# A change to a kernel

A Trainium2 kernel in raw Bass. Each change is traced through the code before it is run; then its result is given, and at the end why.

## The inputs

From the reference program:

~~~python
kernel_name = 'mk_decoder_postln_d1_seqx_r4_9a6dfa'
~~~

The reference program's inputs, by name, type and shape:

~~~text
x: float32 [16, 256, 512]
ctx_2048: float32 [16, 256, 512]
L0_attn_Wq: float32 [512, 512]
L0_attn_bq: float32 [512]
L0_attn_Bq: float32 [16, 512]
L0_attn_Aq: float32 [512, 16]
L0_attn_Wk: float32 [512, 512]
L0_attn_bk: float32 [512]
L0_attn_Bk: float32 [16, 512]
L0_attn_Ak: float32 [512, 16]
L0_attn_Wv: float32 [512, 512]
L0_attn_bv: float32 [512]
L0_attn_Bv: float32 [16, 512]
L0_attn_Av: float32 [512, 16]
L0_attn_Wo: float32 [512, 512]
L0_attn_bo: float32 [512]
L0_attn_Bo: float32 [16, 512]
L0_attn_Ao: float32 [512, 16]
L0_xattn_decay: float32 [1, 16, 1]
L0_ffn_w1: float32 [2048, 512]
L0_ffn_b1: float32 [2048]
L0_ffn_ln_g: float32 [2048]
L0_ffn_ln_b: float32 [2048]
L0_ffn_w2: float32 [512, 2048]
L0_ffn_b2: float32 [512]
~~~

## The kernel

This version passes the check below. Parts that the changes do not touch are left out, as marked.

~~~python
from contextlib import ExitStack
import numpy as np
import concourse.bass as bass
from concourse import mybir
F32 = mybir.dt.float32
F32R = mybir.dt.float32r
BF16 = mybir.dt.bfloat16
FP8 = mybir.dt.float8e4
ACT = mybir.ActivationFunctionType
ALU = mybir.AluOpType
AX_X = mybir.AxisListType.X
P = 128
NB = 16
T = 256
NT = T // P
D = 512
KC = D // P
HEADS = 16
HD = D // HEADS
GH = P // HD
NG = HEADS // GH
RANK = 16
LORA_SCALE = 8.0 / RANK
SM_SCALE = float(HD) ** -0.5
INNER = 2048
FC = INNER // P
FW = 512
NF = INNER // FW
# ... lines 29 to 33 left out
VAR_LIMIT = float(np.finfo(np.float32).max) / D * SCAN_SCALE * SCAN_SCALE
ROUND = 12582912.0
NPART = 3
NROW = NPART * NPART
NROWS = 3
LAST_LAG = 3
def decoder_kernel(nc, x, xT, ctxT, W, Bm, At, bq, bk, bv, bo, decay, w1T, b1, ln_g, ln_b, w2T, b2, out):
    b1_scratch = nc.dram_tensor("b1_scratch", (NPART, INNER), BF16, kind="Internal").ap()
    with ExitStack() as ctx:
        def sb(name, shape, dt):
            return ctx.enter_context(nc.sbuf_tensor(name, shape, dt))
        w_hi = {n: sb(f"w{n}_hi", [P, KC, D], F32R) for n in "qkvo"}
        w_lo = {n: sb(f"w{n}_lo", [P, KC, D], F32R) for n in "qkvo"}
        w1 = sb("w1", [P, KC, INNER], FP8)
        w2 = sb("w2", [P, FC, D], FP8)
        g_tile = sb("g_tile", [P, INNER], F32)
        b_tile = sb("b_tile", [P, INNER], F32)
        b1_rows = sb("b1_rows", [NROW, INNER], BF16)
        bo_tile = sb("bo_tile", [P, D], F32)
        b2_tile = sb("b2_tile", [P, D], F32)
        ident = sb("ident", [P, P], F32)
        ident_bf = sb("ident_bf", [P, P], BF16)
        bias_qk = sb("bias_qk", [P, 2, KC], F32)
        bv_col = sb("bv_col", [P, KC], F32)
        decay_col = sb("decay_col", [P, KC], F32)
        ones = sb("ones", [P, HD], F32)
        neg_half = sb("neg_half", [P, 1], F32)
        neg_round = sb("neg_round", [P, 1], F32)
        w_abs = sb("w_abs", [P, 8], F32)
        w_sum = sb("w_sum", [P, 2], F32)
        w_mean = sb("w_mean", [P, 2], F32)
        w_scale = sb("w_scale", [P, 2], F32)
        xT_in = sb("xT_in", [P, KC, T], F32)
        xT_hi = sb("xT_hi", [P, KC, T], F32R)
        xT_lo = sb("xT_lo", [P, KC, T], F32R)
        qk_parts = [sb(f"qk_parts{i}", [P, 4, T], F32R) for i in range(2)]
        v_sb = [sb(f"v_sb{i}", [P, NT, D], F32) for i in range(2)]
        neg_max = sb("neg_max", [P, GH, NT], F32)
        shift = sb("shift", [P, NT, GH, HD], F32R)
        shift_rows = sb("shift_rows", [P, T], F32R)
        ones_r = sb("ones_r", [P, P], F32R)
        probs = sb("probs", [P, NT, GH, T], F32)
        attn = sb("attn", [P, T], F32)
        attn_hi = sb("attn_hi", [P, KC, T], F32R)
        attn_lo = sb("attn_lo", [P, KC, T], F32R)
        rows = [sb(f"rows{i}", [P, NT, D], F32) for i in range(NROWS)]
        ctx_sb = sb("ctx_sb", [P, KC, T], F32)
# ... lines 81 to 84 left out
        x_round = sb("x_round", [P, D], F32)
        x_q = sb("x_q", [P, NT, D], BF16)
        inv_parts = sb("inv_parts", [P, NT, NROW + 1], BF16)
        xqT = sb("xqT", [P, NT, KC, P], BF16)
        invT = sb("invT", [NROW, NT, P], BF16)
        h = [sb(f"h{i}", [P, INNER], F32) for i in range(2 * NT)]
        hq = sb("hq", [P, INNER], BF16)
        hqT = sb("hqT", [P, FC, P], BF16)
        junk = sb("junk", [P, INNER], BF16)
        junk_x = sb("junk_x", [P, D], BF16)
        fz = sb("fz", [P, NT, 12], F32)
        fs = sb("fs", [P, NT, 8], F32)
        wave = ctx.enter_context(nc.psum_tensor("wave", [P, GH, FW], F32))
        bank = [wave[:, i, :] for i in range(GH)]
        bank += [ctx.enter_context(nc.psum_tensor(f"bank{i}", [P, FW], F32))[:, :] for i in range(GH, 8)]
# ... lines 100 to 103 left out
        u_const = sem("u_const")
        u_gain = sem("u_gain")
        u_w = {n: sem(f"u_w{n}") for n in "qkvo"}
        u_lora = sem("u_lora")
# ... lines 108 to 111 left out
        u_lo = sem("u_lo")
        u_fold = sem("u_fold")
        u_bo = sem("u_bo")
        u_b1 = sem("u_b1")
        u_b1_out = sem("u_b1_out")
        u_b1_in = sem("u_b1_in")
        u_ffw = [sem(f"u_ffw{i}") for i in range(2 * NT)]
        u_abs = sem("u_abs")
        u_tot = sem("u_tot")
        u_scale = sem("u_scale")
        u_mul = sem("u_mul")
        u_tern = sem("u_tern")
        PE, AC, DV, PO, SP = "pe", "act", "dve", "pool", "sp"
        table = [
# ... lines 126 to 128 left out
            (AC, "probs_ready", 8), (AC, "v_stored", 2), (AC, "x_hi", 1), (AC, "qk_hi", 8),
# ... lines 130 to 133 left out
            (DV, "qk_lo", 8), (DV, "max_done", 4), (DV, "shift_split", 8), (DV, "attn_done", 8),
            (DV, "scan_done", 5), (DV, "ln1", 8), (DV, "ln2", 10), (DV, "x_quant", 16),
# ... lines 136 to 140 left out
            (SP, "xT_loaded", 16), (SP, "x_loaded", 16), (SP, "ctx_loaded", 16), (SP, "out_stored", 32),
        ]
        per = {n: k for _, n, k in table}
        S = {n: sem(n) for _, n, _ in table}
        def wait(eng, name, b, k):
            if b * per[name] + k > 0:
                eng.wait_ge(S[name], b * per[name] + k)
# ... lines 148 to 156 left out
        users = [("y", 0, 3, "ln3", 1), ("o", 0, 1, "ln1", 1), ("o", 1, 1, "ln1", 4),
                 ("h", 2, 3, "hqT_stored", 3), ("h", 3, 3, "hqT_stored", 4), ("y", 1, 3, "ln3", 5),
                 ("r", 0, 1, "ln2", 1), ("r", 1, 1, "ln2", 4), ("v", 0, -1, "v_stored", 1),
                 ("v", 1, -1, "v_stored", 2), ("x", 0, 1, "xqT_stored", 2), ("x", 1, 1, "xqT_stored", 4),
                 ("h", 0, 2, "hqT_stored", 1), ("h", 1, 2, "hqT_stored", 2)]
        users += [("f", u, 1, "silu_done", u + 1) for u in range(8)]
        bank_no = {u[:2]: 6 + i % 2 for i, u in enumerate(users)}
        def bank_of(name, index):
            return bank[bank_no[name, index]]
        X_MAX, X_AX, X_INV, X_SC, X_MUL, X_DEQ, X_IDEQ, X_R1, X_R2, X_SS, X_MS, X_RMS = range(12)
        Z_MAX, Z_AX, Z_INV, Z_SC, Z_MUL, Z_DEQ, Z_RMS = range(7)
        H_SUM, H_NMEAN, H_VS, H_VE, H_RSTD, H_NB, H_ZSS, H_ZMS = range(8)
        def lora(m):
            t = (*rows, ctx_sb)[m][0:RANK, :, :].rearrange("p a b -> p (a b)")
            return t[:, 0:D], t[:, D:2 * D]
        staged = {n: h[i][:, :] for i, n in enumerate("qkvo")}
        def flat(t):
            return t.rearrange("p a b -> p (a b)")
        def merge_bank(m, kc):
            return bank[(4 if m == 1 else 0) + kc]
# ... lines 177 to 216 stand in the diff
                             x_q[:, 0, k * FC:(k + 1) * FC]).then_inc(u_b1_out, 16)
# ... lines 218 to 224 stand in the diff
            def load_ctx(b):
                wait(sp, "rT_ready", b - 1, 2)
                if b == 0:
                    sp.wait_ge(u_merge, 4)
                sp.dma_start(ctx_sb[:, :, :], ctxT[b]).then_inc(S["ctx_loaded"], 16)
            def load_rows(b):
                wait(sp, "out_stored", b - NROWS, 32)
                sp.dma_start(rows_of(b)[:, :, :],
                             x[b].rearrange("(q p) d -> p q d", p=P)).then_inc(S["x_loaded"], 16)
            def store_out(b, q):
                wait(sp, "ln3", b, 4 * (q + 1))
                sp.dma_start(out[b, q * P:(q + 1) * P, :], rows_of(b)[:, q, :]).then_inc(S["out_stored"], 16)
            def body(j):
                if alive(j, -1):
                    load_xT(j + 1)
                if alive(j, 3):
                    store_out(j - 3, 0)
# ... lines 242 to 249 stand in the diff
                    if alive(j, 3):
# ... lines 251 to 259 stand in the diff
        def _(po):
            po.memset(ident[:, :], 0.0).then_inc(u_pool, 1)
            po.memset(ones[:, :], 1.0).then_inc(u_pool, 1)
            po.memset(neg_half[:, :], -0.5).then_inc(u_pool, 1)
            po.memset(attn[:, :], 1.0).then_inc(u_pool, 1)
            po.memset(neg_round[:, :], -ROUND).then_inc(u_pool, 1)
            po.wait_ge(u_pool, 1)
            po.affine_select(out=ident[:, :], in_=ident[:, :], compare_op=ALU.not_equal, fill=1.0, base=0,
                             pattern=[[-1, P]], channel_multiplier=1).then_inc(u_pool, 1)
            po.wait_ge(u_pool, 6)
            po.tensor_copy(ident_bf[:, :], ident[:, :]).then_inc(u_pool, 1)
            po.tensor_copy(ones_r[:, :], attn[:, 0:P]).then_inc(u_pool, 1)
            po.wait_ge(u_pool, 8)
            po.memset(attn[:, :], 0.0).then_inc(u_pool, 1)
            po.wait_ge(u_pool, 9)
            po.tensor_copy(flat(shift[:, :, :, :].rearrange("p t j r -> p t (j r)")),
                           attn[:, :]).then_inc(u_pool, 1)
            def x_lo(b):
# ... lines 278 to 280 left out
                po.tensor_tensor(flat(xT_lo[:, :, :]), flat(xT_in[:, :, :]), flat(xT_hi[:, :, :].bitcast(F32)),
                                 ALU.subtract).then_inc(S["x_lo"], 1)
            def attn_split(b, c):
# ... lines 284 to 286 left out
                po.tensor_scalar(attn_hi[:, c, :], attn[:, :], 1.0, 0.0, ALU.mult,
                                 ALU.add).then_inc(S["attn_split"], 1)
# ... lines 289 to 291 left out
            def inverse_std(name, ln, b, q, k):
                wait(po, f"ln{ln}", b, k)
                r = rstd[:, ln - 1, q, :]
                po.tensor_scalar(r[:, 0:1], mean_var[:, ln - 1, q, 1:2], 1.0,
                                 SCAN_EPS if ln == 2 else EPS, ALU.mult, ALU.add).then_inc(S[name], 1)
                wait(po, name, b, 2 * q + 1)
                po.tensor_tensor(r[:, 1:2], r[:, 0:1], neg_half[:, :], ALU.pow).then_inc(S[name], 1)
            def res1(b):
                wait(po, "x_loaded", b, 16)
                for q in range(NT):
                    po.tensor_tensor(rows_of(b)[:, q, :], rows_of(b)[:, q, :], bo_tile[:, :],
                                     ALU.add).then_inc(S["res1"], 1)
            def res2(b):
                wait(po, "x_squared", b, 2)
                for q in range(NT):
                    wait(po, "x_quant", b, 13 + 2 * q)
                    po.tensor_tensor(rows_of(b)[:, q, :], rows_of(b)[:, q, :], b2_tile[:, :],
                                     ALU.add).then_inc(S["res2"], 1)
            def x_rms(b):
                wait(po, "x_squared", b, 2)
                wait(po, "x_quant", b - 1, 5)
                po.tensor_scalar(qx[:, X_MS, :], qx[:, X_SS, :], 1.0 / D, EPS, ALU.mult,
                                 ALU.add).then_inc(S["x_rms"], 1)
# ... lines 315 to 318 left out
            def neg_mean(b, q):
                wait(po, "gelu_done", b, q + 1)
                po.tensor_scalar(fs[:, q, H_NMEAN:H_NMEAN + 1], fs[:, q, H_SUM:H_SUM + 1], -1.0 / INNER, 0.0,
                                 ALU.mult, ALU.add).then_inc(S["h_stat"], 1)
            def h_rstd(b, q):
                f = fs[:, q, :]
                wait(po, "h_var", b, q + 1)
                po.tensor_scalar(f[:, H_VE:H_VE + 1], f[:, H_VS:H_VS + 1], 1.0 / INNER, EPS, ALU.mult,
                                 ALU.add).then_inc(S["h_stat"], 1)
# ... lines 328 to 331 left out
                po.tensor_tensor(f[:, H_NB:H_NB + 1], f[:, H_NMEAN:H_NMEAN + 1], f[:, H_RSTD:H_RSTD + 1],
                                 ALU.mult).then_inc(S["h_stat"], 1)
            def g_mul(b, q):
                wait(po, "h_normed", b, q + 1)
                po.tensor_tensor(h_of(b, q)[:, :], h_of(b, q)[:, :], g_tile[:, :], ALU.mult).then_inc(S["g_mul"], 1)
            def z_rms(b, q):
# ... lines 338 to 340 left out
                po.tensor_scalar(f[:, H_ZMS:H_ZMS + 1], f[:, H_ZSS:H_ZSS + 1], 1.0 / INNER, EPS, ALU.mult,
                                 ALU.add).then_inc(S["z_rms"], 1)
# ... lines 343 to 347 left out
            po.wait_ge(u_bo, 1)
            po.wait_ge(u_const, 16 * 10)
# ... lines 350 to 391 left out
        def _(ac):
            def weight_hi(m, n):
                ac.wait_ge(u_merged, KC * (m + 1))
                ac.activation(flat(w_hi[n][:, :, :]), staged[n], ACT.Identity).then_inc(u_hi, 1)
# ... lines 396 to 401 left out
            def x_hi(b):
                wait(ac, "xT_loaded", b, 16)
                wait(ac, "qk_ready", b - 1, 4)
                wait(ac, "v_ready", b - 1, 2)
                ac.activation(flat(xT_hi[:, :, :]), flat(xT_in[:, :, :]), ACT.Identity).then_inc(S["x_hi"], 1)
            def qk_hi(b, c):
                wait(ac, "qk_ready", b, c + 1)
                wait(ac, "shifted_ready", b, c - 1)
                for i in range(2):
                    ac.activation(qk_parts[c % 2][:, 1 + i, :], bank[5][:, i * T:(i + 1) * T], ACT.Identity,
                                  bias=bias_qk[:, i, c:c + 1]).then_inc(S["qk_hi"], 1)
            def shiftT(b, c):
                wait(ac, "shiftT_ready", b, c + 1)
                wait(ac, "shifted_ready", b, c)
                ac.activation(shift_rows[:, :], bank[0][:, 0:T], ACT.Identity).then_inc(S["shiftT_stored"], 1)
            def v_store(b, q):
                wait(ac, "pv_ready", b - 2, 4)
                wait(ac, "v_ready", b, q + 1)
                ac.activation(v_sb[b % 2][:, q, :], bank_of("v", q), ACT.Identity).then_inc(S["v_stored"], 1)
            def ctx_square(b):
                wait(ac, "ctx_loaded", b, 16)
                ac.activation(flat(ctx_sb[:, :, :]), flat(ctx_sb[:, :, :]), ACT.Square,
# ... lines 424 to 431 left out
            def xqT_store(b, q):
# ... lines 433 to 435 left out
                ac.activation(xqT[:, q, :, :].rearrange("p a b -> p (a b)"), t[:, 0:D],
                              ACT.Identity).then_inc(S["xqT_stored"], 1)
                ac.activation(invT[:, q, :], t[0:NROW, D:D + P], ACT.Identity).then_inc(S["xqT_stored"], 1)
# ... lines 439 to 467 left out
                else:
                    wait(ac, "z_squared", b, 1)
                ac.activation(junk[:, :], h_of(b, q)[:, :], ACT.Square,
                              accum_out=fs[:, q, H_ZSS:H_ZSS + 1]).then_inc(S["z_squared"], 1)
            def hqT_store(b, q):
                wait(ac, "y_ready", b, q)
                for half in range(2):
                    n = 2 * q + half
                    wait(ac, "hT_ready", b, n + 1)
                    ac.activation(hqT[:, half * 8:half * 8 + 8, :].rearrange("p a b -> p (a b)"),
                                  bank_of("h", n).bitcast(BF16), ACT.Identity).then_inc(S["hqT_stored"], 1)
            def ternary_store(n):
                dst = w1[:, n, :] if n < 4 else flat(w2[:, 4 * (n - 4):4 * (n - 3), :])
                ac.wait_ge(u_mul, 2 * n + 2)
                ac.activation(dst, h[n % 4][:, :], ACT.Identity, bias=neg_round[:, :],
                              saturate=False).then_inc(u_tern, 1)
            def weight_sums(n):
                ac.wait_ge(u_ffw[n % 4], 16 * (n // 4 + 1))
# ... lines 486 to 491 stand in the diff
            ac.wait_ge(u_const, 16 * 10)
            qk_hi(0, 0)
            qk_hi(0, 1)
            weight_hi(3, "o")
            v_store(0, 0)
            v_store(0, 1)
            shiftT(0, 0)
            def body(j):
                if alive(j, 0):
                    probs_of(j, 0)
                if alive(j, 2):
                    h_var(j - 2, 0)
                if alive(j, 0):
# ... lines 505 to 516 stand in the diff
                    qk_hi(j, 3)
                if alive(j, -1):
                    x_hi(j + 1)
                if alive(j, 3):
# ... lines 521 to 532 stand in the diff
                if alive(j, -1):
                    qk_hi(j + 1, 0)
                if alive(j, 2):
                    h_norm(j - 2, 1)
                if alive(j, -1):
# ... lines 538 to 549 stand in the diff
                if alive(j, -1):
                    v_store(j + 1, 1)
                if alive(j, 1):
                    x_square(j - 1)
                if alive(j, 0):
                    probs_of(j, 3)
                if alive(j, -1):
                    qk_hi(j + 1, 1)
                if alive(j, 2):
                    z_square(j - 2, 1)
                if alive(j, 1):
                    xqT_store(j - 1, 0)
# ... lines 562 to 573 stand in the diff
                if alive(j, -1):
                    shiftT(j + 1, 0)
                if alive(j, 1):
                    silu(j - 1, 1)
                    gelu(j - 1, 0)
                    gelu(j - 1, 1)
            batches(body)
        @block.vector
        def _(dv):
            def merge(m, n):
                dv.wait_ge(u_w[n], 16)
                dv.wait_ge(u_merge, m + 1)
                for kc in range(KC):
# ... lines 587 to 597 stand in the diff
                                 op=ALU.max, negate=True).then_inc(S["max_done"], 1)
            def shift_split(b, c):
                maxes = neg_max[:, :, :].rearrange("p j t -> p t j")
                wait(dv, "max_done", b, c + 1)
                wait(dv, "shiftT_ready", b, c)
                dv.tensor_copy(shift[:, :, :, 0], maxes).then_inc(S["shift_split"], 1)
                wait(dv, "shift_split", b, 2 * c + 1)
                dv.tensor_tensor(shift[:, :, :, 1], maxes, shift[:, :, :, 0].bitcast(F32),
                                 ALU.subtract).then_inc(S["shift_split"], 1)
            def qk_lo(b, c):
                wait(dv, "qk_hi", b, 2 * (c + 1))
                for i in range(2):
                    parts = qk_parts[c % 2]
                    dv.scalar_tensor_tensor(parts[:, 3 * i, :], bank[5][:, i * T:(i + 1) * T],
                                            bias_qk[:, i, c:c + 1], parts[:, 1 + i, :].bitcast(F32), ALU.add,
                                            ALU.subtract).then_inc(S["qk_lo"], 1)
            def attn_norm(b, c):
                wait(dv, "pv_ready", b, c + 1)
                wait(dv, "attn_done", b, 2 * c)
                wait(dv, "attn_split", b, 2 * c)
                dv.reciprocal(attn[:, :], bank[4][:, T:2 * T]).then_inc(S["attn_done"], 1)
                wait(dv, "attn_done", b, 2 * c + 1)
                dv.tensor_tensor(attn[:, :], bank[4][:, 0:T], attn[:, :], ALU.mult).then_inc(S["attn_done"], 1)
            def scan(b):
                wait(dv, "ctx_squared", b, 1)
                for c in range(KC):
                    dv.tensor_tensor_scan(ctx_sb[:, c, :], decay_col[:, c:c + 1].to_broadcast([P, T]),
                                          ctx_sb[:, c, :], 0.0, ALU.mult, ALU.add).then_inc(S["scan_done"], 1)
                wait(dv, "scan_done", b, KC)
                dv.tensor_scalar(flat(ctx_sb[:, :, :]), flat(ctx_sb[:, :, :]), STATE_MAX, -STATE_MAX, ALU.min,
# ... lines 628 to 634 left out
            def normalise(ln, b, q, x_rows):
                r = rstd[:, ln - 1, q, 1:2]
                wait(dv, f"rstd{ln}", b, 2 * (q + 1))
                if ln == 2:
                    dv.scalar_tensor_tensor(r, mean_var[:, ln - 1, q, 1:2], VAR_LIMIT, r, ALU.is_le,
                                            ALU.mult).then_inc(S["ln2"], 1)
                    wait(dv, "ln2", b, 7 + 2 * q)
                dv.tensor_scalar(x_rows[:, q, :], x_rows[:, q, :], mean_var[:, ln - 1, q, 0:1], r, ALU.subtract,
                                 ALU.mult).then_inc(S[f"ln{ln}"], 1)
            def layernorm1_sum(b, q):
                wait(dv, "o_ready", b, q + 1)
                wait(dv, "res1", b, q + 1)
                dv.tensor_tensor(rows_of(b)[:, q, :], bank_of("o", q), rows_of(b)[:, q, :],
                                 ALU.add).then_inc(S["ln1"], 1)
                statistics(1, b, q, 3 * q + 1, rows_of(b)[:, q, :])
            def layernorm2_sum(b, q):
                wait(dv, "rT_ready", b, q + 1)
                wait(dv, "ln1", b, 7 + q)
                dv.scalar_tensor_tensor(rows_of(b)[:, q, :], bank_of("r", q), SCAN_SCALE, rows_of(b)[:, q, :],
                                        ALU.add, ALU.mult).then_inc(S["ln2"], 1)
                statistics(2, b, q, 3 * q + 1, rows_of(b)[:, q, :])
            def quantise_x(b):
# ... lines 657 to 666 left out
                done(dv.tensor_reduce(f(X_MAX), rows_of(b)[:, :, :], axis=AX_X, op=ALU.max,
                                      apply_absolute_value=True))
                wait(dv, "x_rms", b, 2)
                done(dv.tensor_tensor(f(X_AX), f(X_MAX), f(X_RMS), ALU.mult))
                done(dv.tensor_scalar(f(X_INV), f(X_AX), 1e-5, 1.0 / QMAX, ALU.max, ALU.mult))
                done(dv.reciprocal(f(X_SC), f(X_INV)))
                done(dv.tensor_tensor(f(X_MUL), f(X_SC), f(X_RMS), ALU.mult))
                done(dv.tensor_scalar(f(X_DEQ), f(X_INV), w_mean[:, 0:1], None, ALU.mult))
                done(dv.reciprocal(f(X_IDEQ), f(X_DEQ)))
                left = f(X_IDEQ)
                for k in range(NPART):
                    part = inv_parts[:, :, NPART * k:NPART * (k + 1)]
                    done(dv.tensor_copy(part, left.unsqueeze(2).to_broadcast([P, NT, NPART])))
                    if k < NPART - 1:
                        rest = f((X_R1, X_R2)[k])
                        done(dv.tensor_tensor(rest, left, inv_parts[:, :, NPART * k], ALU.subtract))
                        left = rest
                for q in range(NT):
                    done(dv.tensor_scalar(x_round[:, :], rows_of(b)[:, q, :], qx[:, X_MUL, q:q + 1], ROUND,
                                          ALU.mult, ALU.add))
                    done(dv.tensor_scalar(x_q[:, q, :], x_round[:, :], ROUND + QMAX, ROUND, ALU.min, ALU.subtract))
            def z_add(b, q):
                wait(dv, "g_mul", b, q + 1)
                dv.tensor_tensor(h_of(b, q)[:, :], h_of(b, q)[:, :], b_tile[:, :], ALU.add).then_inc(S["z_added"], 1)
                wait(dv, "z_added", b, 2 * q + 1)
                dv.tensor_reduce(fz[:, q, Z_MAX:Z_MAX + 1], h_of(b, q)[:, :], axis=AX_X, op=ALU.max,
                                 apply_absolute_value=True).then_inc(S["z_added"], 1)
            def quantise_z(b, q):
# ... lines 695 to 700 left out
                    wait(dv, "z_quant", b, step[0])
                wait(dv, "z_added", b, 2 * (q + 1))
                wait(dv, "z_rms", b, 2 * (q + 1))
                done(dv.tensor_tensor(f(Z_AX), f(Z_MAX), f(Z_RMS), ALU.mult))
                done(dv.tensor_scalar(f(Z_INV), f(Z_AX), 1e-5, 1.0 / QMAX, ALU.max, ALU.mult))
                done(dv.reciprocal(f(Z_SC), f(Z_INV)))
                done(dv.tensor_tensor(f(Z_MUL), f(Z_SC), f(Z_RMS), ALU.mult))
                wait(dv, "ln3", b - 1, 4 * q + 1)
                done(dv.tensor_scalar(f(Z_DEQ), f(Z_INV), w_mean[:, 1:2], None, ALU.mult))
                wait(dv, "z_squared", b, q + 1)
                done(dv.tensor_scalar(h_of(b, q)[:, :], h_of(b, q)[:, :], f(Z_MUL), ROUND, ALU.mult, ALU.add))
                wait(dv, "hT_ready", b, 2 * q)
                done(dv.tensor_scalar(hq[:, :], h_of(b, q)[:, :], ROUND + QMAX, ROUND, ALU.min, ALU.subtract))
            def layernorm3_sum(b, q):
                wait(dv, "y_ready", b, q + 1)
                wait(dv, "res2", b, q + 1)
                dv.scalar_tensor_tensor(rows_of(b)[:, q, :], bank_of("y", q), fz[:, q, Z_DEQ:Z_DEQ + 1],
                                        rows_of(b)[:, q, :], ALU.mult, ALU.add).then_inc(S["ln3"], 1)
# ... lines 719 to 746 stand in the diff
            dv.wait_ge(u_b1, 1)
            dv.tensor_tensor(b1_r1, b1_col, b1_p[0], ALU.subtract).then_inc(u_b1, 1)
            dv.wait_ge(u_b1, 2)
            dv.tensor_copy(b1_p[1], b1_r1).then_inc(u_b1, 1)
            dv.wait_ge(u_b1, 3)
# ... lines 752 to 763 stand in the diff
                    qk_lo(j, 2)
                if alive(j, 1):
# ... lines 766 to 774 stand in the diff
                    attn_norm(j, 0)
                if alive(j, 1):
                    layernorm1_sum(j - 1, 1)
                if alive(j, 0):
                    qk_lo(j, 3)
# ... lines 780 to 792 stand in the diff
                    layernorm3_sum(j - 3, 1)
                if alive(j, 1):
                    layernorm2_sum(j - 1, 0)
# ... lines 796 to 804 stand in the diff
                if alive(j, 3):
                    normalise(3, j - 3, 1, rows_of(j - 3))
                if alive(j, 0):
                    attn_norm(j, 2)
                if alive(j, 1):
                    normalise(2, j - 1, 0, rows_of(j - 1))
                    normalise(2, j - 1, 1, rows_of(j - 1))
                if alive(j, 2):
                    z_add(j - 2, 1)
# ... lines 814 to 822 stand in the diff
                if alive(j, 0):
                    attn_norm(j, 3)
                if alive(j, -1):
                    qk_lo(j + 1, 1)
                if alive(j, 2):
                    quantise_z(j - 2, 1)
                if alive(j, 0):
                    scan(j)
            batches(body)
        @block.tensor
        def _(pe):
            pe.wait_ge(u_lora, 16 * 8)
            def lora_product(m):
                lora_B, lora_A = lora(m)
                if m >= 2:
                    pe.wait_ge(u_merged, KC * m if m == 3 else KC)
                for kc in range(KC):
                    last = pe.matmul(merge_bank(m, kc)[:, :], lora_B[:, kc * P:(kc + 1) * P], lora_A,
# ... lines 841 to 844 left out
            def split_product(psum, terms):
                pairs = [p for lh, ll, rh, rl in terms for p in ((lh, rh), (lh, rl), (ll, rh))]
                for i, (lhsT, rhs) in enumerate(pairs):
                    last = pe.matmul(psum, lhsT, rhs, start=(i == 0), stop=(i == len(pairs) - 1))
                return last
            def qk(b, c):
                wait(pe, "x_lo", b, 1)
                wait(pe, "qk_lo", b, 2 * c)
                for i, n in enumerate("qk"):
                    last = split_product(
                        bank[5][:, i * T:(i + 1) * T],
                        [(w_hi[n][:, kc, c * P:(c + 1) * P], w_lo[n][:, kc, c * P:(c + 1) * P],
                          xT_hi[:, kc, :], xT_lo[:, kc, :]) for kc in range(KC)])
                last.then_inc(S["qk_ready"], 1)
            def scores(b, c):
                wait(pe, "qk_lo", b, 2 * (c + 1))
                wait(pe, "probs_ready", b, 2 * c)
                parts = qk_parts[c % 2]
                for qt in range(NT):
                    for i, (qp, kp) in enumerate(((0, 2), (1, 2), (1, 3))):
                        for head in range(GH):
                            at = slice(head * HD, (head + 1) * HD)
                            last = pe.matmul(bank[head][:, qt * T:(qt + 1) * T],
# ... lines 868 to 870 left out
            def shiftT(b, c):
                wait(pe, "shift_split", b, 2 * (c + 1))
                for qt in range(NT):
                    last = pe.transpose(bank[0][:, qt * P:(qt + 1) * P],
                                        shift[:, qt, :, :].rearrange("p j r -> p (j r)").bitcast(F32), ident[:, :])
                last.then_inc(S["shiftT_ready"], 1)
            def shifted(b, c):
                wait(pe, "shiftT_stored", b, c + 1)
                parts = qk_parts[c % 2]
                for kt in range(NT):
                    ks = slice(kt * P, (kt + 1) * P)
                    for i, (qp, kp) in enumerate(((0, 2), (1, 2), (1, 3), (None, None))):
                        for head in range(GH):
                            at = slice(head * HD, (head + 1) * HD)
                            keys = ones_r[at, :] if kp is None else parts[at, kp, ks]
                            queries = shift_rows[at, :] if qp is None else parts[at, qp, :]
                            last = pe.matmul(bank[head][:, kt * T:(kt + 1) * T], keys, queries,
                                             start=(i == 0), stop=(i == 3))
                last.then_inc(S["shifted_ready"], 1)
            def weighted(b, c):
                wait(pe, "attn_done", b, 2 * c)
                wait(pe, "v_stored", b, 2)
                wait(pe, "probs_ready", b, 2 * (c + 1))
                for kt in range(NT):
                    for i in range(GH):
                        ch = (GH * c + i) * HD
                        pe.matmul(bank[4][i * HD:(i + 1) * HD, 0:T], v_sb[b % 2][:, kt, ch:ch + HD], probs[:, kt, i, :],
                                  start=(kt == 0), stop=(kt == NT - 1))
                for kt in range(NT):
                    for i in range(GH):
                        last = pe.matmul(bank[4][i * HD:(i + 1) * HD, T:2 * T], ones[:, :], probs[:, kt, i, :],
                                         start=(kt == 0), stop=(kt == NT - 1))
                last.then_inc(S["pv_ready"], 1)
            def take(j, name, index, needs, b, k):
# ... lines 905 to 914 left out
                return bank[where]
            def v(j, q):
                p = take(j, "v", q, "x_lo", j + 1, 1)
                split_product(p[:, :], [(xT_hi[:, kc, q * P:(q + 1) * P], xT_lo[:, kc, q * P:(q + 1) * P],
                                         w_hi["v"][:, kc, :], w_lo["v"][:, kc, :])
                                        for kc in range(KC)]).then_inc(S["v_ready"], 1)
            def o(j, q):
                p = take(j, "o", q, "attn_split", j - 1, 8)
                split_product(p[:, :], [(attn_hi[:, kc, q * P:(q + 1) * P], attn_lo[:, kc, q * P:(q + 1) * P],
                                         w_hi["o"][:, kc, :], w_lo["o"][:, kc, :])
                                        for kc in range(KC)]).then_inc(S["o_ready"], 1)
            def r(j, q):
                p = take(j, "r", q, "scan_done", j - 1, 5)
                for kc in range(KC):
                    last = pe.transpose(p[:, kc * P:(kc + 1) * P], ctx_sb[:, kc, q * P:(q + 1) * P], ident[:, :])
                last.then_inc(S["rT_ready"], 1)
            def xq(j, q):
                p = take(j, "x", q, "x_quant", j - 1, 14 + 2 * q)[:, :].bitcast(BF16)
                for kc in range(KC):
                    pe.transpose(p[:, kc * P:(kc + 1) * P], x_q[:, q, kc * P:(kc + 1) * P], ident_bf[:, :])
                pe.transpose(p[0:NROW, D:D + P], inv_parts[:, q, 0:NROW], ident_bf[:, :]).then_inc(S["xT_ready"], 1)
            def f(j, u):
                q, n = divmod(u, NF)
                p = take(j, "f", u, "xqT_stored", j - 1, 2 * (q + 1))
                for kc in range(KC):
                    pe.matmul(p[:, :], xqT[:, q, kc, :], w1[:, kc, n * FW:(n + 1) * FW], start=(kc == 0), stop=False)
                pe.matmul(p[:, :], invT[:, q, :], b1_rows[:, n * FW:(n + 1) * FW], start=False,
                          stop=True).then_inc(S["f_ready"], 1)
            def hT(j, n):
                q = n // 2
                p = take(j, "h", n, "z_quant", j - 2 - q, 7 * (q + 1))[:, :].bitcast(BF16)
                for i in range(8):
                    k = 8 * (n % 2) + i
                    last = pe.transpose(p[:, i * P:(i + 1) * P], hq[:, k * P:(k + 1) * P], ident_bf[:, :])
                last.then_inc(S["hT_ready"], 1)
            def y(j, q):
                p = take(j, "y", q, "hqT_stored", j - 3, 2 * (q + 1))
# ... lines 952 to 957 stand in the diff
            lora_product(3)
            pe.wait_ge(u_const, 16 * 10)
            pe.wait_ge(u_merged, KC * 4)
            for kc in range(KC):
                last = pe.matmul(bank[4][:, :], bv_col[:, kc:kc + 1].to_broadcast([P, P]),
                                 staged["o"][:, kc * D:(kc + 1) * D], start=(kc == 0), stop=(kc == KC - 1))
            last.then_inc(u_fold, 1)
            pe.wait_ge(u_pool, 10)
            scores(0, 0)
            v(-1, 0)
            v(-1, 1)
            shiftT(0, 0)
            pe.wait_ge(u_bo, 1)
# ... lines 971 to 982 stand in the diff
                    o(j, 0)
                if alive(j, 0):
                    qk(j, 2)
                    scores(j, 1)
                    weighted(j, 0)
                if alive(j, 1):
                    o(j, 1)
                if alive(j, 0):
                    shiftT(j, 1)
                if alive(j, 3):
                    hT(j, 2)
                    hT(j, 3)
                if alive(j, 0):
                    shifted(j, 1)
# ... lines 997 to 1002 stand in the diff
                    shiftT(j, 2)
                if alive(j, 1):
                    r(j, 0)
                    r(j, 1)
                if alive(j, 0):
                    shifted(j, 2)
                if alive(j, -1):
                    qk(j + 1, 0)
                if alive(j, 0):
                    scores(j, 3)
                    weighted(j, 2)
                if alive(j, -1):
                    v(j, 0)
                if alive(j, 0):
                    shiftT(j, 3)
                if alive(j, -1):
                    v(j, 1)
                if alive(j, 0):
# ... lines 1021 to 1032 left out
                if j == 1:
                    pe.wait_ge(u_tern, 8)
                    pe.wait_ge(u_b1_in, 16 * NPART)
# ... lines 1036 to 1046 left out
def kernel(**inputs):
# ... lines 1048 to 1053 left out
    def channels_first(v):
        return v.reshape(NB, T, KC, P).transpose(0, 3, 2, 1)
    put("x", a["x"])
    put("xT", channels_first(a["x"]))
    put("ctxT", channels_first(a["ctx_2048"]))
    for n in "qkvo":
        put(f"W{n}", a[f"L0_attn_W{n}"].T.reshape(KC, P, D).transpose(1, 0, 2))
        put(f"B{n}", a[f"L0_attn_B{n}"])
        put(f"A{n}", a[f"L0_attn_A{n}"].T)
    for n in "qkv":
        put(f"b{n}", a[f"L0_attn_b{n}"].reshape(KC, P).T)
    put("bo", a["L0_attn_bo"].reshape(1, D))
    put("decay", a["L0_xattn_decay"].reshape(NG, GH).T)
    put("w1T", a["L0_ffn_w1"].T.reshape(KC, P, INNER).transpose(1, 0, 2))
    put("w2T", a["L0_ffn_w2"].T.reshape(FC, P, D).transpose(1, 0, 2))
    put("b1", a["L0_ffn_b1"].reshape(P, FC))
    put("ln_g", a["L0_ffn_ln_g"].reshape(1, INNER))
    put("ln_b", a["L0_ffn_ln_b"].reshape(1, INNER))
    put("b2", a["L0_ffn_b2"].reshape(1, D))
# ... lines 1073 to 1075 left out
    out = nc.dram_tensor("out", (NB, T, D), F32, kind="ExternalOutput").ap()
    decoder_kernel(nc, ap["x"], ap["xT"], ap["ctxT"], {n: ap[f"W{n}"] for n in "qkvo"},
                   {n: ap[f"B{n}"] for n in "qkvo"}, {n: ap[f"A{n}"] for n in "qkvo"},
                   ap["bq"], ap["bk"], ap["bv"], ap["bo"], ap["decay"], ap["w1T"], ap["b1"],
                   ap["ln_g"], ap["ln_b"], ap["w2T"], ap["b2"], out)
    res = run_bass_kernel_spmd(nc, [arrays], core_ids=[0])
    return res.results[0]["out"]
~~~

## The check

Each version is built for the chip and then run in the instruction-level simulator with its race detector on. The run must end, and the outputs must be finite and agree with the reference within bounds. A version can fail by a data race, a semaphore race, a deadlock, NaN or inf, wrong values, a read of memory that it has not written, or a refusal by the build. The simulator fills memory that was never written with NaN and refuses most reads of bytes that still belong to an earlier tile.

## Change 1, to the kernel above

~~~diff
--- before.py
+++ after.py
@@ -177,40 +177,19 @@
         block = ctx.enter_context(nc.Block())
         @block.sync
         def _(sp):
-            for m, n in enumerate("qkvo"):
+            for n in "qkvo":
                 sp.dma_start(staged[n], flat(W[n])).then_inc(u_w[n], 16)
-                if n == "q":
-                    for r in range(4):
-                        lora_B, lora_A = lora(r)
-                        sp.dma_start(lora_B, Bm["qkvo"[r]]).then_inc(u_lora, 16)
-                        sp.dma_start(lora_A, At["qkvo"[r]]).then_inc(u_lora, 16)
-                    sp.dma_start(xT_in[:, :, :], xT[0]).then_inc(S["xT_loaded"], 16)
-                    sp.dma_start(bias_qk[:, 0, :], bq).then_inc(u_const, 16)
-                    sp.dma_start(bias_qk[:, 1, :], bk).then_inc(u_const, 16)
-                    sp.dma_start(bv_col[:, :], bv).then_inc(u_const, 16)
-                    for r in range(GH):
-                        sp.dma_start(decay_col[r * HD:(r + 1) * HD, :],
-                                     decay[r:r + 1, :].to_broadcast([HD, KC])).then_inc(u_const, 16)
-                    sp.dma_start(bo_tile[:, :], bo.to_broadcast([P, D])).then_inc(u_const, 16)
-                    sp.dma_start(b2_tile[:, :], b2.to_broadcast([P, D])).then_inc(u_const, 16)
-                    sp.dma_start(x_round[:, 0:FC], b1).then_inc(u_const, 16)
-            def ffn_chunk(i):
-                n = i % 8
-                src = w1T[:, n, :] if n < 4 else flat(w2T[:, 4 * (n - 4):4 * (n - 3), :])
-                if i < 3:
-                    sp.wait_ge(u_lo, i + 1)
-                elif i == 3:
-                    sp.wait_ge(u_lo, 4)
-                    sp.wait_ge(u_bo, 1)
-                elif i < 12:
-                    sp.wait_ge(u_abs, i - 3)
-                else:
-                    sp.wait_ge(u_tern, i - 11)
-                sp.dma_start(h[i % 4][:, :], src).then_inc(u_ffw[i % 4], 16)
+            sp.dma_start(bias_qk[:, 0, :], bq).then_inc(u_const, 16)
+            sp.dma_start(bias_qk[:, 1, :], bk).then_inc(u_const, 16)
+            sp.dma_start(bv_col[:, :], bv).then_inc(u_const, 16)
+            for r in range(GH):
+                sp.dma_start(decay_col[r * HD:(r + 1) * HD, :],
+                             decay[r:r + 1, :].to_broadcast([HD, KC])).then_inc(u_const, 16)
+            sp.dma_start(bo_tile[:, :], bo.to_broadcast([P, D])).then_inc(u_const, 16)
+            sp.dma_start(b2_tile[:, :], b2.to_broadcast([P, D])).then_inc(u_const, 16)
+            sp.dma_start(x_round[:, 0:FC], b1).then_inc(u_const, 16)
             sp.dma_start(g_tile[:, :], ln_g.to_broadcast([P, INNER])).then_inc(u_gain, 16)
             sp.dma_start(b_tile[:, :], ln_b.to_broadcast([P, INNER])).then_inc(u_gain, 16)
-            for i in range(3):
-                ffn_chunk(i)
             sp.wait_ge(u_b1, 5)
             for k in range(NPART):
                 sp.dma_start(b1_scratch[k].rearrange("(p f) -> p f", p=P),
@@ -218,7 +197,18 @@
             sp.wait_ge(u_b1_out, 16 * NPART)
             for k in range(NPART):
                 sp.dma_start(b1_rows[k * NPART:(k + 1) * NPART, :], b1_scratch).then_inc(u_b1_in, 16)
-            ffn_chunk(3)
+            def ffn_chunk(n):
+                src = w1T[:, n, :] if n < 4 else flat(w2T[:, 4 * (n - 4):4 * (n - 3), :])
+                if n < 3:
+                    sp.wait_ge(u_lo, n + 1)
+                elif n == 3:
+                    sp.wait_ge(u_lo, 4)
+                    sp.wait_ge(u_bo, 1)
+                else:
+                    sp.wait_ge(u_tern, n - 3)
+                sp.dma_start(h[n % 4][:, :], src).then_inc(u_ffw[n % 4], 16)
+            for n in range(4):
+                ffn_chunk(n)
             def load_xT(b):
                 wait(sp, "x_lo", b - 1, 1)
                 sp.dma_start(xT_in[:, :, :], xT[b]).then_inc(S["xT_loaded"], 16)
@@ -242,8 +232,8 @@
                 if j == 0:
                     load_ctx(0)
                     load_rows(0)
-                    for i in range(4, 12):
-                        ffn_chunk(i)
+                    for n in range(4, 8):
+                        ffn_chunk(n)
                 else:
                     if alive(j, 0):
                         load_ctx(j)
@@ -251,9 +241,6 @@
                         store_out(j - 3, 1)
                     if alive(j, 0):
                         load_rows(j)
-                if j == 1:
-                    for i in range(12, 16):
-                        ffn_chunk(i)
             batches(body)
             wait(sp, "out_stored", NB - 1, 32)
         @block.gpsimd
@@ -486,6 +473,11 @@
                 if n:
                     ac.wait_ge(u_abs, n)
                 ac.activation(junk[:, :], h[n % 4][:, :], ACT.Abs, accum_out=w_abs[:, n:n + 1]).then_inc(u_abs, 1)
+            for r in range(4):
+                lora_B, lora_A = lora(r)
+                ac.dma_start(lora_B, Bm["qkvo"[r]]).then_inc(u_lora, 16)
+                ac.dma_start(lora_A, At["qkvo"[r]]).then_inc(u_lora, 16)
+            ac.dma_start(xT_in[:, :, :], xT[0]).then_inc(S["xT_loaded"], 16)
             x_hi(0)
             for m, n in enumerate("qkv"):
                 weight_hi(m, n)
@@ -505,12 +497,9 @@
                     qk_hi(j, 2)
                 if alive(j, 2):
                     h_norm(j - 2, 0)
-                if j == 0:
-                    weight_sums(0)
-                    weight_sums(1)
-                if j == 1:
-                    ternary_store(0)
-                    ternary_store(1)
+                if j < 2:
+                    weight_sums(4 * j + 0)
+                    weight_sums(4 * j + 1)
                 if alive(j, 0):
                     shiftT(j, 1)
                     probs_of(j, 1)
@@ -521,12 +510,9 @@
                     hqT_store(j - 3, 1)
                 if alive(j, 2):
                     h_var(j - 2, 1)
-                if j == 0:
-                    weight_sums(2)
-                    weight_sums(3)
-                if j == 1:
-                    ternary_store(2)
-                    ternary_store(3)
+                if j < 2:
+                    weight_sums(4 * j + 2)
+                    weight_sums(4 * j + 3)
                 if alive(j, 0):
                     shiftT(j, 2)
                     probs_of(j, 2)
@@ -538,12 +524,9 @@
                     v_store(j + 1, 0)
                 if alive(j, 2):
                     z_square(j - 2, 0)
-                if j == 0:
-                    weight_sums(4)
-                    weight_sums(5)
-                if j == 1:
-                    ternary_store(4)
-                    ternary_store(5)
+                if j < 2:
+                    ternary_store(4 * j + 0)
+                    ternary_store(4 * j + 1)
                 if alive(j, 0):
                     shiftT(j, 3)
                     ctx_square(j)
@@ -562,12 +545,10 @@
                     xqT_store(j - 1, 1)
                 if alive(j, 2):
                     hqT_store(j - 2, 0)
-                if j == 0:
-                    weight_sums(6)
-                    weight_sums(7)
+                if j < 2:
+                    ternary_store(4 * j + 2)
+                    ternary_store(4 * j + 3)
                 if j == 1:
-                    ternary_store(6)
-                    ternary_store(7)
                     ac.wait_ge(u_tern, 8)
                 if alive(j, 1):
                     silu(j - 1, 0)
@@ -587,11 +568,10 @@
                     w = staged[n][:, kc * D:(kc + 1) * D]
                     dv.scalar_tensor_tensor(w, merge_bank(m, kc)[:, :], LORA_SCALE, w, ALU.mult,
                                             ALU.add).then_inc(u_merged, 1)
+            def weight_lo(m, n):
                 dv.wait_ge(u_hi, m + 1)
                 dv.tensor_tensor(flat(w_lo[n][:, :, :]), staged[n], flat(w_hi[n][:, :, :].bitcast(F32)),
                                  ALU.subtract).then_inc(u_lo, 1)
-            for m, n in enumerate("qkv"):
-                merge(m, n)
             def maxima(b, c):
                 wait(dv, "scores_ready", b, c + 1)
                 dv.tensor_reduce(neg_max[:, :, :], wave[:, :, :].rearrange("p j (t k) -> p j t k", t=NT), axis=AX_X,
@@ -719,28 +699,22 @@
                 statistics(3, b, q, 4 * q + 1, rows_of(b)[:, q, :])
             def ternary(n):
                 w = h[n % 4][:, :]
-                dv.wait_ge(u_ffw[n % 4], 16 * (2 + n // 4 + 1))
-                dv.tensor_scalar(w, w, w_scale[:, n // 4:n // 4 + 1], ROUND, ALU.mult, ALU.add).then_inc(u_mul, 1)
+                g = n // 4
+                dv.tensor_scalar(w, w, w_scale[:, g:g + 1], ROUND, ALU.mult, ALU.add).then_inc(u_mul, 1)
                 dv.wait_ge(u_mul, 2 * n + 1)
                 dv.tensor_scalar(w, w, ROUND + 1.0, ROUND - 1.0, ALU.min, ALU.max).then_inc(u_mul, 1)
-            def weight_scales():
+            def weight_scale(g):
                 dv.wait_ge(u_gain, 16 * 2)
-                dv.wait_ge(u_abs, 8)
-                dv.tensor_reduce(w_sum[:, :], w_abs[:, :].rearrange("p (a b) -> p a b", a=2), axis=AX_X,
+                dv.wait_ge(u_abs, 4 * (g + 1))
+                dv.tensor_reduce(w_sum[:, g:g + 1], w_abs[:, 4 * g:4 * g + 4], axis=AX_X,
                                  op=ALU.add).then_inc(u_scale, 1)
-                dv.wait_ge(u_tot, 1)
-                dv.tensor_scalar(w_mean[:, :], bank[6][:, 0:2], 1.0 / (D * INNER), 1e-5, ALU.mult,
+                dv.wait_ge(u_tot, g + 1)
+                dv.tensor_scalar(w_mean[:, g:g + 1], bank[7][:, 0:1], 1.0 / (D * INNER), 1e-5, ALU.mult,
                                  ALU.max).then_inc(u_scale, 1)
-                dv.wait_ge(u_scale, 2)
-                dv.reciprocal(w_scale[:, :], w_mean[:, :]).then_inc(u_scale, 1)
-                dv.wait_ge(u_scale, 3)
-                dv.wait_ge(u_b1_out, 16 * NPART)
-            qk_lo(0, 0)
-            qk_lo(0, 1)
-            merge(3, "o")
+                dv.wait_ge(u_scale, 3 * g + 2)
+                dv.reciprocal(w_scale[:, g:g + 1], w_mean[:, g:g + 1]).then_inc(u_scale, 1)
+                dv.wait_ge(u_scale, 3 * (g + 1))
             dv.wait_ge(u_const, 16 * 10)
-            dv.wait_ge(u_fold, 1)
-            dv.tensor_tensor(bo_tile[:, :], bank[4][:, :], bo_tile[:, :], ALU.add).then_inc(u_bo, 1)
             b1_col, b1_r1, b1_r2 = (x_round[:, k * FC:(k + 1) * FC] for k in range(3))
             b1_p = [x_q[:, 0, k * FC:(k + 1) * FC] for k in range(3)]
             dv.tensor_copy(b1_p[0], b1_col).then_inc(u_b1, 1)
@@ -752,12 +726,22 @@
             dv.tensor_tensor(b1_r2, b1_r1, b1_p[1], ALU.subtract).then_inc(u_b1, 1)
             dv.wait_ge(u_b1, 4)
             dv.tensor_copy(b1_p[2], b1_r2).then_inc(u_b1, 1)
+            merge(0, "q")
+            merge(1, "k")
+            weight_lo(0, "q")
+            weight_lo(1, "k")
+            merge(2, "v")
+            qk_lo(0, 0)
+            weight_lo(2, "v")
+            merge(3, "o")
+            qk_lo(0, 1)
+            weight_lo(3, "o")
+            dv.wait_ge(u_fold, 1)
+            dv.tensor_tensor(bo_tile[:, :], bank[4][:, :], bo_tile[:, :], ALU.add).then_inc(u_bo, 1)
             dv.wait_ge(u_pool, 10)
             maxima(0, 0)
             shift_split(0, 0)
             def body(j):
-                if j == 1:
-                    weight_scales()
                 if alive(j, 3):
                     layernorm3_sum(j - 3, 0)
                 if alive(j, 0):
@@ -766,9 +750,6 @@
                     layernorm1_sum(j - 1, 0)
                 if alive(j, 3):
                     normalise(3, j - 3, 0, rows_of(j - 3))
-                if j == 1:
-                    ternary(0)
-                    ternary(1)
                 if alive(j, 0):
                     maxima(j, 1)
                     shift_split(j, 1)
@@ -780,13 +761,12 @@
                 if alive(j, 1):
                     normalise(1, j - 1, 0, rows_of(j - 1))
                     normalise(1, j - 1, 1, rows_of(j - 1))
-                if j == 1:
-                    ternary(2)
-                    ternary(3)
                 if alive(j, 0):
                     maxima(j, 2)
                     shift_split(j, 2)
                     attn_norm(j, 1)
+                if j < 2:
+                    weight_scale(j)
                 if alive(j, 2):
                     z_add(j - 2, 0)
                 if alive(j, 3):
@@ -796,9 +776,9 @@
                     layernorm2_sum(j - 1, 1)
                 if alive(j, -1):
                     qk_lo(j + 1, 0)
-                if j == 1:
-                    ternary(4)
-                    ternary(5)
+                if j < 2:
+                    ternary(4 * j)
+                    ternary(4 * j + 1)
                 if alive(j, 0):
                     maxima(j, 3)
                     shift_split(j, 3)
@@ -814,9 +794,9 @@
                     quantise_z(j - 2, 0)
                 if alive(j, 1):
                     quantise_x(j - 1)
-                if j == 1:
-                    ternary(6)
-                    ternary(7)
+                if j < 2:
+                    ternary(4 * j + 2)
+                    ternary(4 * j + 3)
                 if alive(j, -1):
                     maxima(j + 1, 0)
                     shift_split(j + 1, 0)
@@ -952,6 +932,15 @@
                 for k in range(FC):
                     last = pe.matmul(p[:, :], hqT[:, k, :], w2[:, k, :], start=(k == 0), stop=(k == FC - 1))
                 last.then_inc(S["y_ready"], 1)
+            def weight_total(g):
+                pe.wait_ge(u_scale, 3 * g + 1)
+                if g == 0:
+                    wait(pe, "v_stored", 0, 2)
+                else:
+                    wait(pe, "ln1", 0, 1)
+                pe.matmul(bank[7][:, 0:1], ones[:, 0:1].to_broadcast([P, P]), w_sum[:, g:g + 1], start=True,
+                          stop=True).then_inc(u_tot, 1)
+                pe.wait_ge(u_scale, 3 * g + 2)
             pe.wait_ge(u_lo, 2)
             qk(0, 0)
             qk(0, 1)
@@ -971,12 +960,6 @@
             pe.wait_ge(u_lo, 4)
             shifted(0, 0)
             def body(j):
-                if j == 1:
-                    pe.wait_ge(u_scale, 1)
-                    wait(pe, "v_stored", 1, 2)
-                    pe.matmul(bank[6][:, 0:2], ones[:, 0:1].to_broadcast([P, P]), w_sum[:, :], start=True,
-                              stop=True).then_inc(u_tot, 1)
-                    pe.wait_ge(u_scale, 2)
                 if alive(j, 3):
                     y(j, 0)
                 if alive(j, 1):
@@ -997,6 +980,8 @@
                     qk(j, 3)
                     scores(j, 2)
                     weighted(j, 1)
+                if j < 2:
+                    weight_total(j)
                 if alive(j, 3):
                     y(j, 1)
                 if alive(j, 0):
~~~

### Trace

1. Hunks in order.
- SP prologue: the lora and `xT[0]` DMAs leave SP. `ffn_chunk` covers 8 chunks instead of 16 and starts after the b1 round trip.
- SP `body`: chunks 4..7 at j=0; chunks 12..15 are gone.
- ACT prologue: issues 8 lora DMAs (`rows`, `ctx_sb`, `u_lora`) and `xT_in` (`xT_loaded`).
- ACT `body`: `weight_sums(4j..4j+3)` and `ternary_store(4j..4j+3)` for j<2 (`h`, `w_abs`, `w1`, `w2`, `u_abs`, `u_tern`).
- DVE: `merge` splits into `merge` and `weight_lo`. `weight_scales` becomes `weight_scale(g)` (bank 7, `u_scale`, `u_tot`). `ternary` loses its `u_ffw` wait, and the wait on `u_b1_out` goes. The prologue is reordered and `ternary` is moved.
- PE: `weight_total(g)` on `bank[7][:, 0:1]` replaces the bank 6 matmul.

2. Constants and SP. `u_const` gets 2+1+4+1+1+1 = 10 DMAs, matching `16 * 10`. SP then meets `sp.wait_ge(u_b1, 5)`. Could DVE withhold it? DVE's first wait is now `u_const`, followed by the five b1 steps, which need only each other. SP passes.

3. Lora DMAs on ACT. PE waits `u_lora` for 16*8, the full count of eight DMAs, so no partial count is used. `xT_loaded` reaches 16 from ACT. The next increment comes from `load_xT(1)`, behind `wait(sp, "x_lo", 0, 1)`, and x_lo(0) reads the loaded tile. `load_ctx(0)` waits `u_merge` 4, and `load_rows(0)` follows it on SP, so the lora tiles are read before they are overwritten.

4. DVE prologue by hand. merge(0) and merge(1) bring `u_merged` to 8. `weight_lo(0)` needs `u_hi` 1, whose ACT instruction waits `u_merged` 4; `weight_lo(1)` needs `u_hi` 2, which needs 8. `u_lo`=2 releases PE's qk(0,0). merge(2) needs `u_merge` 3. The lines that call products 0 to 2 lie in the omission before `pe.wait_ge(u_lo, 2)`; only `lora_product(3)` is printed after it. Product 2 needs `u_merged` 4, present. ACT weight_hi(2) then needs 12, present. qk_lo(0,0) waits `qk_hi` 2, and ACT gets there after weight_hi(2). PE's qk(0,1) waits `qk_lo` 2, then product 3 waits 12. DVE's weight_lo(2) has `u_hi` 3. merge(3) gets `u_merge` 4, qk_lo(0,1) gets `qk_hi` 4, and weight_lo(3) gets `u_hi` 4. The fold has `u_merged` 16, then `u_bo`. No cycle.

5. Is `w_lo["v"]` ready for v(-1,0), given that qk_lo(0,0) now precedes it? PE waits `u_merged` 16 before v(-1,0). The last of those increments belongs to merge(3), issued on DVE after weight_lo(2). The Trainium skill's PSUM page calls the VectorE queue strict FIFO, and its VectorE page has the next op held until the pipe empties after each op. merge(3) completing therefore covers weight_lo(2). `w_lo["o"]` has `pe.wait_ge(u_lo, 4)`. Closed.

6. Merge banks. Products 0, 2 and 3 use banks 0..3, product 1 banks 4..7. Product 2 follows merge 0, and product 3 follows merge 2 (12). qk(0,0) in bank 5 follows `u_lo` 2, which is issued after merge(1) on the same FIFO. Scores in banks 0..3 follow `u_merged` 16. Closed.

7. `h` reuse. Chunk 0 waits `u_lo` 1; weight_lo(0) had waited `u_hi` 1, so both readers of staged q are finished. Chunk 3 waits `u_lo` 4 and `u_bo` 1, which covers the fold's read. `weight_sums(0)` waits `u_ffw[0]` 16. weight_scale(0) waits `u_abs` 4, meaning four chunks landed and were read. ternary(0) writes h[0] with `u_mul` 1, 2, and `ternary_store(0)` waits 2. Chunk 4 waits `u_tern` 1; chunk 7 waits 4. At j=1 `weight_sums(4)` waits `u_ffw[0]` 32, sums 4..7 reach `u_abs` 8, and weight_scale(1) stands before ternary(4). The removed `u_ffw` wait is covered. silu follows `ac.wait_ge(u_tern, 8)`.

8. The lost wait on `u_b1_out`: can quantise_x(0) write `x_q` while the b1 DMA reads it? SP waits `u_b1_out` 48 before chunk 0. Chunk 0 feeds `u_ffw[0]`, then `u_abs`, then weight_scale(0) at j=0, while quantise_x(0) runs at j=1. The order holds through this chain.

9. Bank 7. The `users` list alternates 6, 7: o0, h2, y1, r1, v1, x1, h1 and odd f take bank 7. At j=0 the last user is v(-1,1), and `wait(pe, "v_stored", 0, 2)` asks for 2, its store. At j=1 v(0,1) was followed by o for batch 0, q 0; its reader is layernorm1_sum(0,0), whose first increment makes `ln1` 1, the awaited value. hT(2) is not alive there. The next writers, v(0,1) at j=0 and r(1,1) at j=1, come after `pe.wait_ge(u_scale, 3 * g + 2)`, when DVE has read the total. No collision or overwrite.

10. `u_scale`: g=0 gives 1, 2, 3; g=1 gives 4, 5, 6. PE waits 1, 2, 4, 5; DVE waits 2, 3, 5, 6; `u_tot` 1, 2. All increments are DVE's in order. The matmul is F32 on both sides, one column, `start=True`. The reduce takes [P,4] to [P,1]. `w_mean[:, 0:1]` exists before quantise_x(0), and column 1 before quantise_z(0) at j=2.

11. Deadlock at j=0. PE in weight_total(0) waits for DVE, which has attn_norm(0,1) ahead (`pv_ready` 2, from weighted(0,1) earlier on PE), then `u_abs` 4. ACT reaches sums 2 and 3 after x_hi(1), which needs `qk_ready` 4 (qk(0,3), earlier on PE) and load_xT(1), first in SP's body. ACT's shiftT(0,2) comes after the sums. ternary(0) follows qk_lo(1,0), which needs qk(1,0) and qk_hi(1,0); both precede the stores. SP holds in chunks 4..7 until `u_tern` 4; ctx(0), rows(0) and xT(1) are already issued, so ACT is not starved.

12. Deadlock at j=1. Sums 6 and 7 need chunks 6 and 7, issued in SP's j=0, and x_hi(2), whose load heads SP's j=1. DVE's weight_scale(1) precedes layernorm2_sum(0,0), which needs r, and PE's weight_total(1) precedes r. The new link is that r(0) now needs attn_norm(1,1), hence Pool's attn_split(1,0). Pool's body order is left out; a res1(1) placed before that split would close a cycle through load_ctx(1). No printed line shows such a placement.

13. Other memory. `neg_round` is read by `ternary_store(0)` at j=0: `u_mul` comes from DVE, which waited `u_pool` 10. `junk` is rewritten by sums 4..7 behind `u_abs` n. Pool's `g_tile` keeps DVE's `u_gain` wait upstream.

14. Weighing. No fault was found. The riskiest new access is the total in bank 7 at j=1, closed by `wait(pe, "ln1", 0, 1)` and the `u_scale` wait after it. What remains is the unseen Pool order. The forecast is a pass.

Verdict before the run: it passes the check (chance of passing: 87 in 100).

### Result

The version passed the check. It also gave the right result on a Trainium2 chip.

## Why change 1 passed

A near version deadlocked:

~~~text
DeadlockException: Deadlock detected!
simulate(): machine quiescent with 13 timeline(s) still parked — deadlock:
  Core 0: DVE waits for ACT, ACT waits for PE, PE waits for DVE.
  Core 0: DVE is stuck at I-3768 (TensorScalarPtr, kernel.py:591): qk_hi (Sem141) is 8 and must be >= 10. ACT I-1765 (Activation, kernel.py:398) would add 1, but comes 6 instructions after I-1757, where ACT is stuck; 119 more instructions would add to it.
[cut]
~~~

From that version to this one:

~~~diff
--- before.py
+++ after.py
@@ -766,4 +766,6 @@
                     shift_split(j, 2)
                     attn_norm(j, 1)
+                if j < 2:
+                    weight_scale(j)
                 if alive(j, 2):
                     z_add(j - 2, 0)
@@ -776,5 +778,4 @@
                     qk_lo(j + 1, 0)
                 if j < 2:
-                    weight_scale(j)
                     ternary(4 * j)
                     ternary(4 * j + 1)
~~~

The fragile point is the j=0 handshake. PE issues `weight_total(0)` before `qk(j + 1, 0)`, and its first line, `pe.wait_ge(u_scale, 3 * g + 1)`, holds PE until DVE's reduce in `weight_scale(0)` makes `u_scale` 1. DVE must therefore reach `weight_scale(j)` before anything that needs `qk(1, 0)`. Here it stands after `attn_norm(j, 1)` and ahead of `qk_lo(j + 1, 0)`. Its own needs are met earlier. `pv_ready` 2 comes from `weighted(0, 1)`, ahead on PE, and `u_abs` 4 comes from ACT's sums 0 to 3, ahead of `shiftT(0, 2)` there.

The near version had `weight_scale(j)` after `qk_lo(j + 1, 0)`. The message shows DVE parked with `qk_hi` at 8, needing 10, which fits `wait(dv, "qk_hi", b, 2 * (c + 1))` at b=1, c=0: 8 + 2. ACT had not reached that increment and waited for PE, and PE waited for DVE, likely in `weight_total(0)` on `u_scale`; the part of the message shown prints neither PE's nor ACT's semaphore.

The deciding rule comes from the code, confirmed by the message: in-order queues must not place a producer behind a wait that depends on its own consumer. The second total has the same shape: `weight_scale(1)` also precedes `layernorm2_sum(0, 0)`, which needs `r(1, 0)`, issued after `weight_total(1)`.

The trace in hindsight. The forecast was right. Step 11 decided it: it followed PE, DVE, ACT and SP through j=0. It listed what is ahead of `weight_scale(0)` but never stated that `qk_lo(1,0)` must stay behind it, and step 14 ranked bank 7 as the riskiest instead.

Step 5 is false where it has "the next op held until the pipe empties after each op": the VectorE page says an op that is not held starts earlier. The strict FIFO it also cites is stated.

Steps 4 and 12 met left-out lines: the calls of products 0 to 2 and Pool's order. The pass shows that neither closes a cycle in the simulator, and the chip run finished too.

To carry over. When a two-way exchange between engines is inserted into in-order streams, check that each side's producer is issued ahead of every wait that depends on work the other engine issues after its blocking wait; here, `weight_scale(j)` before `qk_lo(j + 1, 0)`.
